# Chunked state-space layer followed by a selective-scan layer over image batches

A Trainium2 kernel in raw Bass, and a series of changes to it. Each change is traced through the code, then its result is given.

Each full pass over the slots runs the first layer for image b + 1 and the selective scan of image b, with every engine walking the same slot numbers in its own queue. The first layer splits 1024 tokens into NCH = 8 chunks. The tensor engine makes transposes, row sums, the B-by-C product and chunk outputs in eight named PSUM banks, the scalar engine copies the transposes and exponentiates the row sums, and the vector and GpSimd engines scale, add and normalise. Two-slot SBUF buffers such as xtok, yint, att and y0 are indexed by c % 2. Order across engines comes only from semaphores: a Signal counts a fixed number of increments per image, and `at(n, k)` turns image and step into the value waited for.

## The inputs

The reference program's inputs, by name, type and shape:

~~~text
x: float32 [16, 192, 32, 32]
L0_conv_in_proj_w: float32 [844, 192]
L0_conv_conv_w: float32 [448, 1, 3, 3]
L0_conv_conv_b: float32 [448]
L0_conv_dt_bias: float32 [12]
L0_conv_A_log: float32 [12]
L0_conv_D: float32 [12]
L0_conv_norm_w: float32 [384]
L0_conv_norm_b: float32 [384]
L0_conv_out_proj_w: float32 [192, 384]
L1_conv_W_proj: float32 [416, 192]
L1_conv_b_proj: float32 [416]
L1_conv_A_log: float32 [192, 16]
L1_conv_D: float32 [192]
L1_conv_dt_bias: float32 [192]
L1_conv_W_out: float32 [192, 192]
L1_conv_b_out: float32 [192]
~~~

## The kernel

This version passes the check below. Parts that the changes do not touch are left out, as marked.

~~~python
from contextlib import ExitStack
import concourse.bass as bass
from concourse import mybir
ALU = mybir.AluOpType
ACT = mybir.ActivationFunctionType
F32 = mybir.dt.float32
BF16 = mybir.dt.bfloat16
AX_X = mybir.AxisListType.X
P = 128
B, C, H, W = 16, 192, 32, 32
L = H * W
Q = 128
NCH = L // Q
CB_ = C - P
GROUP = 6
GEPS = 1e-5
LEPS = 1e-5
DI = 384
NS = 32
NH = 12
HD = 32
XM = DI // P
CONVD = DI + 2 * NS
PROJ0 = 2 * DI + 2 * NS + NH
ZD = DI + NH
HPB = 4
NRB = NH // HPB
MASKED = -1e30
S1 = 16
PROJ1 = 2 * C + 2 * S1
BLK = 32
SG = P // BLK
NG = S1 // SG
NB = C // BLK
WB = P // BLK
HALF = L // 2
CPH = HALF // Q
HU = NG * NB
UNITS = 2 * HU
SLOTS = UNITS
FILLS = 9
FILL_AT = (0, 0, 1, 1, 1, 1, 2, 2, 2)
FILL_COPY_AT = (0, 0, 1, 1, 2, 2, 2, 3, 3)
CONV_ORDER = (0, 3, 1, 2)
CONV_AT = (3, 5, 7, 10)
IM_AT = (2, 3, 4, 7)
IM_FILLS = (2, 6, 4, 9)
CONV_BANKS = ((6, 7), (4, 5), (6, 7), (4, 5))
BC_CONV = 1
PW = W + 1
TAPW = 6
IML = (H + 2) * PW + 1
IMB = (H // 2 + 2) * PW + 1
STAGE = IML + 2
BSTAGE = IMB + 2
SSD_AT = 13
SSD_LAST = 9
PRE_AT = SSD_AT + 2 * (NCH - 1) + SSD_LAST
P1_AT = (4, 4, 5, 7, 7, 8, 9, 10)
EARLY_AT = 42
END_AT = (37, 10)
END_STEPS = 4
COL_DB, COL_D, COL_BC = C, 2 * P, 2 * C
WCOLS = 2 * C + 2 * S1
PIECE = (0, 2)
MID = 1
P1_TILES = (("dA", 0), ("BC", 0), ("xA", 0), ("xdB", 0), ("xdB", 1), ("dA", 1), ("xA", 1), ("BC", 1))
K_BC, K_XA, K_MID, K_D2, K_X2 = 2, 3, 5, 6, 7
K_ALL = len(P1_TILES)
BC_STORE_AT, MID_STORE_AT, LAST_STORE_AT = 5, 6, 8
OUT_AT = 19
SLOTS_DU, DRING, WRING, HRING, CRING = 4, 3, 2, 3, 6
LEAD = 3
BATCH = 2
BATCHES = UNITS // BATCH
HALF_BATCHES = HU // BATCH
WIDE = NG * WB
WIDE_BATCHES = WIDE // BATCH
# ... lines 79 to 83 left out
def last_of_group(i0, g):
    return i0 + WIDE + (NB - WB) * (g + 1) - 1
def block_load(i):
    return i // HU * NB + unit(i)[1]
def decay_bank(i):
    if i < 8 or i >= 38:
        return i % 2
    return 6 + i % 2 if 31 <= i < 36 else None
DECAY_HOME = [i % DRING + 8 if decay_bank(i) is None else decay_bank(i) for i in range(UNITS)]
DECAY_BEFORE = [max((j for j in range(i - UNITS, i) if DECAY_HOME[j % UNITS] == DECAY_HOME[i])) for i in range(UNITS)]
LOADS = 2 * NB
FIRST_USE = [min(i for i in range(UNITS) if block_load(i) == j) for j in range(LOADS)]
LAST_USE = [max(i for i in range(UNITS) if block_load(i) == j) for j in range(LOADS)]
class Signal:
    def __init__(self, sem, per_image):
        self.sem, self.per_image = sem, per_image
    def at(self, n, k):
        return n * self.per_image + k
class Steps:
    def __init__(self, eng, raised, n):
        self.eng, self.raised, self.n, self.done = eng, raised, n, 0
    def __call__(self, ins):
        self.done += 1
        ins.then_inc(self.raised.sem, 1)
        self.eng.wait_ge(self.raised.sem, self.raised.at(self.n, self.done))
def build(nc, scratch, x_d, inw_d, cw_d, cb_d, dtb_d, alog0_d, d0_d, nw_d, nb_d, outw_d,
          wp_d, bp_d, alog1_d, d1_d, dtb1_d, wo_d, bo_d, out_d):
    with ExitStack() as ctx:
        def sb(name, shape, dt=F32):
            return ctx.enter_context(nc.sbuf_tensor(name, shape, dt))
        def sem(name):
            return ctx.enter_context(nc.semaphore(name))
        def sig(name, per_image):
            return Signal(sem(name), per_image)
        bank = [ctx.enter_context(nc.psum_tensor(f"bank{i}", [P, 512], F32)) for i in range(8)]
        B_GATE, B_OUT, B_YSUM = 0, 1, 2
        B_XY, B_CBT, B_STATE = 3, 4, 5
        B_LAST = ((6, 7), (0, 1))
        FILL_BANKS = (3, 4, 5)
        B_CSUM = 3
        ROW_BANKS = (6, 6, 7)
# ... lines 125 to 142 left out
        diag1b = sb("diag1b", [P, P])
        wcv = sb("wcv", [P, 8 * TAPW, BLK])
        cb = sb("cb", [P, XM + 1])
        cbx = sb("cbx", [P, XM])
        dtb = sb("dtb", [P, NH])
        aneg0 = sb("aneg0", [P, NH])
        dhead = sb("dhead", [P, NH])
        xd = sb("xd", [P, DI])
        nwc = sb("nwc", [P, XM])
        nbc = sb("nbc", [P, XM])
        aneg1 = sb("aneg1", [P, NG * NB])
        d1c = sb("d1c", [P, 2])
        boc = sb("boc", [P, 2])
        xa = sb("xa", [P, L])
# ... lines 157 to 190 left out
        def part(n):
            at[0] += n
            return ssd[:, at[0] - n:at[0]]
# ... lines 194 to 209 left out
        def decay_of(i):
            return dec[:, DECAY_HOME[i] - 8, :] if DECAY_HOME[i] >= 8 else bank[DECAY_HOME[i]][:, :]
# ... lines 212 to 214 left out
        bc_d = nc.dram_tensor("bc_rows", (2, S1, 2, HALF), F32, kind="Internal").ap()
# ... lines 216 to 254 left out
        wend_ready = sig("wend_ready", 1)
        xt_ps = sig("xt_ps", NCH)
        xt_copied = sig("xt_copied", NCH)
        cb_ps = sig("cb_ps", NCH)
        row_ps = sig("row_ps", NCH * NRB)
        row_exp = sig("row_exp", NCH * NRB)
        att_ready = sig("att_ready", NCH)
        xw_ready = sig("xw_ready", NCH - 1)
        state_ps = sig("state_ps", NCH - 1)
        inter_ps = sig("inter_ps", NCH - 1)
        state_ready = sig("state_ready", NCH - 1)
        yint_ready = sig("yint_ready", NCH - 1)
        xd_made = sig("xd_made", NCH - 1)
        yxd_ready = sig("yxd_ready", NCH)
        y_ps = sig("y_ps", NCH)
        y0_ready = sig("y0_ready", NCH)
        lve_ready = sig("lve_ready", NCH)
        lrs_ready = sig("lrs_ready", NCH)
        ynorm_ready = sig("ynorm_ready", NCH)
        yt_ps = sig("yt_ps", NCH)
# ... lines 275 to 308 left out
        block = ctx.enter_context(nc.Block())
        def bc(ap, shape):
            return ap.to_broadcast(shape)
        def chunk_at(s, stage):
            c, odd = divmod(s - SSD_AT - stage, 2)
            return c if not odd and 0 <= c < NCH else -1
        def passes(eng, run):
            run(-1, 1, False, False, True, True)
            run(0, 0, True, False, True, True)
            with eng.Fori(0, (B - 4) // 2) as i:
                run(2 * i + 1, 1, True, True, True, True)
                run(2 * i + 2, 0, True, True, True, True)
            run(B - 3, 1, True, True, True, True)
            run(B - 2, 0, True, True, True, False)
            run(B - 1, 1, True, True, False, False)
            run(B, 0, False, True, False, False)
# ... lines 325 to 362 left out
        def _(sp):
            n = [0]
            def load(dst, src):
                sp.dma_start(dst, src, allow_slow_non_contiguous=True).then_inc(s_wload, 16)
                n[0] += 1
            def load_x(k):
                sp.dma_start(xa[:, :], x_d[k, 0:P, :]).then_inc(x_loaded.sem, 16)
                sp.dma_start(xb[:, :], x_d[k, P:C, :]).then_inc(x_loaded.sem, 16)
# ... lines 371 to 386 left out
                load(cbx[(1 - q) * CB_:(2 - q) * CB_, :], cb_d[0:DI].rearrange("(m p) -> p m", p=P)[q * CB_:(q + 1) * CB_, :])
            load(cb[:, 0:XM], cb_d[0:DI].rearrange("(m p) -> p m", p=P))
            for h in range(2):
                load(cb[h * 2 * NS:(h + 1) * 2 * NS, XM:XM + 1], cb_d[DI:CONVD].rearrange("(p a) -> p a", a=1))
            load(dtb[:, :], dtb_d.partition_broadcast(P))
            load(aneg0[:, :], alog0_d.partition_broadcast(P))
            load(dhead[:, :], d0_d.partition_broadcast(P))
            load(nwc[:, :], nw_d.rearrange("(m p) -> p m", p=P))
            load(nbc[:, :], nb_d.rearrange("(m p) -> p m", p=P))
            for k in range(NB):
                for g in range(NG):
                    load(aneg1[:, g * NB + k:g * NB + k + 1], alog1_d[k * BLK:(k + 1) * BLK, g * SG:(g + 1) * SG])
            load(d1c[:, 0:1], d1_d[0:P].rearrange("(p a) -> p a", a=1))
# ... lines 400 to 419 left out
            def keep_rows(h):
                for w in range(2):
                    sp.dma_start(bc_d[h, :, w, :], bcm[w * S1:(w + 1) * S1, h, :]).then_inc(kept_bc.sem, 16)
            def read_block(j, par):
                hf, k = divmod(j, NB)
                src = kept[par, hf, k * BLK:(k + 1) * BLK, :, :].rearrange("d k t -> d (k t)").unsqueeze(1)
                dst = durep[:, j % SLOTS_DU, :, :].rearrange("p k t -> p (k t)")
                sp.dma_start(dst, bc(src, [BLK, SG, 2 * HALF])).then_inc(du_read[j % SLOTS_DU].sem, 16)
            def read_rows(hf, g):
                src = bc_d[hf, SG * g:SG * (g + 1), :, :].rearrange("n w t -> n (w t)").unsqueeze(0)
                dst = bcrep[:, g, :, :].rearrange("p w t -> p (w t)")
                sp.dma_start(dst, bc(src, [BLK, SG, 2 * HALF])).then_inc(bc_read[g].sem, 16)
            def reads(b, s, par, prev):
                if s == 0:
# ... lines 434 to 520 left out
        def _(pool):
            done = [0]
            def made_before(ins):
                done[0] += 1
                ins.then_inc(s_pool, 1)
                pool.wait_ge(s_pool, done[0])
            made_before(nc.gpsimd.memset(wt1b[CB_:P, :], 0.0))
            made_before(nc.gpsimd.memset(wt0b[CB_:P, :], 0.0))
            made_before(nc.gpsimd.memset(xnb[CB_:P, :], 0.0))
            nc.gpsimd.memset(boc[:, :], 0.0).then_inc(s_const, 1)
            pool.wait_ge(s_const, 1)
            made_before(nc.gpsimd.memset(xnb[CB_:CB_ + 2, :], 1.0))
            for t in (ident, identb, maskneg):
# ... lines 534 to 551 left out
            for t, off in ((ga[:, :], 0), (gb[0:CB_, :], P)):
# ... lines 553 to 555 left out
                made_before(nc.gpsimd.affine_select(out=v, in_=v, compare_op=ALU.is_ge, fill=0.0,
                                                    base=GROUP - 1 - off,
                                                    pattern=[[GROUP, 43], [0, GROUP]], channel_multiplier=-1))
            nc.gpsimd.memset(carry[:, :], 0.0).then_inc(s_const, 1)
            pool.wait_ge(s_const, 2)
            pool.wait_ge(s_prep, PREPS)
            def group_rstd(n, g):
                pool.wait_ge(gve_ready.sem, gve_ready.at(n, g + 1))
                nc.gpsimd.tensor_tensor(gr[:, :], gv[:, :], neghalf[:, :], ALU.pow).then_inc(grstd_ready.sem, 1)
            def scaled_x(n, c):
                pool.wait_ge(xt_copied.sem, xt_copied.at(n, c + 1))
                if c == 0:
                    pool.wait_ge(wend_ready.sem, wend_ready.at(n, 1))
                if c >= 2:
                    pool.wait_ge(state_ps.sem, state_ps.at(n, c - 1))
                nc.gpsimd.tensor_tensor(xw[:, c % 2, :].rearrange("p (h d) -> p h d", d=HD),
                                        xtok[:, c % 2, 0:DI].rearrange("p (h d) -> p h d", d=HD),
                                        bc(wend[:, c, :].unsqueeze(2), [P, NH, HD]), ALU.mult).then_inc(xw_ready.sem, 1)
            def plus_dx(n, c):
                by_head = xtok[:, c % 2, 0:DI].rearrange("p (h d) -> p h d", d=HD)
                factor = bc(dhead[:, :].unsqueeze(2), [P, NH, HD])
                if c == 0:
                    nc.gpsimd.tensor_tensor(yint[:, 0, :].rearrange("p (h d) -> p h d", d=HD), by_head, factor,
                                            ALU.mult).then_inc(yxd_ready.sem, 1)
                    return
                pool.wait_ge(yxd_ready.sem, yxd_ready.at(n, c))
                nc.gpsimd.tensor_tensor(xd[:, :].rearrange("p (h d) -> p h d", d=HD), by_head, factor,
                                        ALU.mult).then_inc(xd_made.sem, 1)
                pool.wait_ge(xd_made.sem, xd_made.at(n, c))
                pool.wait_ge(yint_ready.sem, yint_ready.at(n, c))
                nc.gpsimd.tensor_tensor(yint[:, c % 2, :], yint[:, c % 2, :], xd[:, :], ALU.add).then_inc(yxd_ready.sem, 1)
            def layer_rstd(n, c):
                pool.wait_ge(lve_ready.sem, lve_ready.at(n, c + 1))
                nc.gpsimd.tensor_tensor(lrs[:, c % 2:c % 2 + 1], lve[:, c % 2:c % 2 + 1], neghalf[:, 0:1],
                                        ALU.pow).then_inc(lrs_ready.sem, 1)
            def first_block(n, s):
                c = chunk_at(s, 1)
                if c >= 0:
                    if c < NCH - 1:
                        scaled_x(n, c)
                    else:
                        pool.wait_ge(xt_copied.sem, xt_copied.at(n, NCH))
                c = chunk_at(s, 2)
                if c >= 0:
                    plus_dx(n, c)
                c = chunk_at(s, 4)
                if c >= 0:
                    layer_rstd(n, c)
                if s == PRE_AT + 3:
                    group_rstd(n, 1)
            def second_half(n, s, par):
                for piece in (MID, 2):
                    if s == piece + 1:
                        pool.wait_ge(delta_ready.sem, delta_ready.at(n, piece + 1))
                        pool.wait_ge(p1_copied.sem, p1_copied.at(n, (K_MID, K_X2)[piece - 1]))
                        nc.gpsimd.tensor_tensor(u1[:, piece, :], delta[:, piece, :], xcm[:, piece, :], ALU.mult).then_inc(u1_later.sem, 1)
            def states_by_c(n, i, prev):
                hf, (g, k) = i // HU, unit(i)
                pool.wait_ge(scanned.sem, scanned.at(n, i + 1))
                if k == 0:
                    pool.wait_ge(bc_read[g].sem, bc_read[g].at(n, 16 * (hf + 1)))
                if i == last_of_group(0, 0):
                    pool.wait_ge(kept_bc.sem, kept_bc.at(n, 16 * 4))
                if i >= CRING or prev:
                    pool.wait_ge(y_sum_ps.sem, y_sum_ps.at(n, (i - CRING) // BATCH + 1))
                nc.gpsimd.tensor_tensor(hc[:, i % CRING, :], hst[:, i % HRING, :], bcrep[:, g, 1, :],
                                        ALU.mult).then_inc(hc_ready.sem, 1)
            def run(b, par, scan, end, first, more):
                for s in range(SLOTS if scan or first else 2):
                    if s < 2:
# ... lines 626 to 638 left out
        def _(act):
            nc.scalar.preload_act_table_set(EXP_LN)
            act.wait_ge(s_const, 2)
            for j, (_, n, kn, outs) in enumerate(jobs):
                act.wait_ge(s_wps, j + 1)
                for dst, s, w in outs:
                    src = bank[j % 8][0:kn, s:s + w]
                    nc.scalar.copy(dst, src).then_inc(s_wev, 1)
            act.wait_ge(s_wload, 16 * NLOADS)
            nc.scalar.activation(aneg0[:, :], aneg0[:, :], ACT.Exp).then_inc(s_wev, 1)
            nc.scalar.activation(aneg1[:, :], aneg1[:, :], ACT.Exp).then_inc(s_wev, 1)
            act.wait_ge(s_prep, PREPS)
            def staged(t, r0):
                return t[:, r0 * PW + 1:r0 * PW + 1 + 16 * PW].rearrange("p (r w) -> p r w", w=PW)[:, :, 0:W]
            def copy_conv(n, u):
                m = CONV_ORDER[u]
                act.wait_ge(conv_ps.sem, conv_ps.at(n, u + 1))
                for h in range(2):
                    t = slice(h * HALF, (h + 1) * HALF)
                    for q in range(2):
                        if m < XM:
                            r, r0 = slice(q * 64, q * 64 + 64), slice(h * 64, h * 64 + 64)
                            bias = cb if q == h else cbx
                            ins = nc.scalar.activation(xs[m][r, t], bank[CONV_BANKS[u][q]][r0, :], ACT.Silu, bias=bias[r0, m:m + 1])
                        else:
                            r = slice(64 * h + NS * q, 64 * h + NS * (q + 1))
                            ins = nc.scalar.activation((bs, cs_)[q][0:NS, t], bank[CONV_BANKS[u][h]][r, :], ACT.Silu,
                                                       bias=cb[r, XM:XM + 1])
                    ins.then_inc(conv_done.sem, 1)
                nc.scalar.preload_act_table_set(EXP_LN)
            def copy_fill(n, k):
                ps = bank[FILL_BANKS[k % 3]]
                act.wait_ge(fill_ps.sem, fill_ps.at(n, k + 1))
                if k == 6:
                    ins = nc.scalar.copy(dtx[:, :, :].rearrange("p c h -> p (c h)"), ps[:, 0:NCH * NH])
                elif k == 4:
                    ins = nc.scalar.copy(staged(bcst, 1), ps[:, :].rearrange("p (r w) -> p r w", w=W))
                elif k == 5:
                    r = 17 * PW + 1
                    nc.scalar.copy(bcst[0:64, r:r + W], ps[0:64, 0:W])
                    ins = nc.scalar.copy(bcst[64:P, 1:W + 1], ps[64:P, 0:W])
                else:
                    m, h = FILL_TILES[k]
                    if m == 2:
                        act.wait_ge(im_landed[0].sem, im_landed[0].at(n, 16 * 8))
                    ins = nc.scalar.copy(staged(stage[m % 2], 1 + 16 * h), ps[:, :].rearrange("p (r w) -> p r w", w=W))
                ins.then_inc(fill_copied.sem, 1)
# ... lines 686 to 694 left out
                                               bias=ncs[:, c, h:h + 1])
                ins.then_inc(row_exp.sem, 1)
            def first_block(n, s, step, par, last, again):
                for k, at in enumerate(FILL_COPY_AT):
                    if s == at:
                        copy_fill(n, k)
                for u, at in enumerate(CONV_AT):
                    if s == at + 1:
                        copy_conv(n, u)
                if s == 4:
                    act.wait_ge(dtx_ready.sem, dtx_ready.at(n, 1))
                    step(nc.scalar.activation(dte[:, :, :], dtx[:, :, :], ACT.Abs))
                    nc.scalar.activation(dte[:, :, :], dte[:, :, :], ACT.Exp, scale=-1.0).then_inc(dte_ready.sem, 1)
                    act.wait_ge(dte_ready.sem, dte_ready.at(n, 1))
                    nc.scalar.activation(dtl[:, :, :], dte[:, :, :], ACT.Ln, bias=1.0).then_inc(dtl_ready.sem, 1)
                if s == 6:
                    act.wait_ge(csum_ready.sem, csum_ready.at(n, 1))
                    nc.scalar.activation(lndt[:, :, :], lndt[:, :, :], ACT.Ln).then_inc(lndt_ready.sem, 1)
                    nc.scalar.activation(cexp[:, :, :, :], csum[:, :, :, :], ACT.Exp).then_inc(cexp_ready.sem, 1)
                    nc.scalar.activation(wend[:, :, :], wend[:, :, :], ACT.Exp).then_inc(wexp_ready.sem, 1)
                c = chunk_at(s, 2)
                if c >= 0:
                    exp_rows(n, c, 1)
                c = chunk_at(s, 6)
                if c >= 0:
                    act.wait_ge(yt_ps.sem, yt_ps.at(n, c + 1))
                    if c >= 2:
                        act.wait_ge(o0_ps.sem, o0_ps.at(n, c - 1))
                    for m in range(XM):
                        ins = nc.scalar.activation(yzt[:, c % 2, m, :], bank[B_CBT][:, (m + 1) * Q:(m + 2) * Q],
                                                   ACT.Identity, bias=nbc[:, m:m + 1], scale=nwc[:, m:m + 1])
                    ins.then_inc(yt_made.sem, 1)
                c = chunk_at(s, 2)
                if c >= 0:
                    exp_rows(n, c, 2)
                c = chunk_at(s, 1)
                if c >= 0:
                    exp_rows(n, c, 0)
                    act.wait_ge(xt_ps.sem, xt_ps.at(n, c + 1))
                    if c >= 2:
                        act.wait_ge(xw_ready.sem, xw_ready.at(n, c - 1))
                        act.wait_ge(state_ps.sem, state_ps.at(n, c - 1))
                        act.wait_ge(yxd_ready.sem, yxd_ready.at(n, c - 1))
                    nc.scalar.copy(xtok[:, c % 2, :], bank[B_XY][:, :]).then_inc(xt_copied.sem, 1)
                for k in range(K_ALL):
                    if s == PRE_AT + P1_AT[k] + 1:
                        copy_projected(n, k, last)
                if s == PRE_AT + 5:
                    softplus_parts(n, 0, step)
# ... lines 744 to 788 left out
            def copy_wide(n, hf):
                act.wait_ge(y_sum_ps.sem, y_sum_ps.at(n, HALF_BATCHES * hf + WIDE_BATCHES))
                nc.scalar.copy(y1a[:, :], bank[B_YSUM][:, :]).then_inc(y1_copied.sem, 1)
            def copy_rest(n, hf):
                r = slice(hf * CB_, (hf + 1) * CB_)
                act.wait_ge(y_sum_ps.sem, y_sum_ps.at(n, HALF_BATCHES * (hf + 1)))
                nc.scalar.copy(y1b[r, :], bank[B_YSUM][r, :]).then_inc(y1_copied.sem, 1)
            def finish(n, s, h, par):
                j = s - END_AT[h]
                t = slice(h * HALF, (h + 1) * HALF)
                if j == 1:
                    act.wait_ge(o1_ps.sem, o1_ps.at(n, 2 * h + 1))
                    nc.scalar.activation(x1a[par][:, t], bank[B_LAST[h][0]][:, :], ACT.Identity,
                                         bias=boc[:, 0:1]).then_inc(out_ready.sem, 1)
                if j == 3:
                    act.wait_ge(o1_ps.sem, o1_ps.at(n, 2 * h + 2))
                    nc.scalar.activation(x1b[par][:, t], bank[B_LAST[h][1]][0:CB_, :], ACT.Identity,
                                         bias=boc[0:CB_, 1:2]).then_inc(out_ready.sem, 1)
            def run(b, par, scan, end, first, more):
                step = Steps(act, act_steps, b + 1)
                mid_step = Steps(act, act_mid_steps, b)
# ... lines 810 to 834 left out
        def _(dve):
            dve.wait_ge(s_const, 2)
            nc.vector.tensor_reduce(sel[:, :], ident[:, :].rearrange("p (c n) -> p c n", n=SG), AX_X, ALU.add).then_inc(s_prep, 1)
            nc.vector.tensor_reduce(eye, ident[:, :].rearrange("p (g c) -> p c g", c=BLK), AX_X, ALU.add).then_inc(s_prep, 1)
            dve.wait_ge(s_wload, 16 * NLOADS)
            dve.wait_ge(s_prep, 2)
            wv = wcv[:, :, :].rearrange("p (f b) c -> p f b c", f=2)
            taps = [BLK, 24, BLK]
            for r in range(4):
                rows = slice(r * BLK, (r + 1) * BLK)
                for off, tap in ((0, r % 2), (1, 2)):
                    if off == 0 or r % 2:
                        w = cwr[rows, :, :].rearrange("p b t -> p (b t)")[:, tap::3]
                        nc.vector.tensor_tensor(wv[rows, off, :, :], bc(eye[rows, :].unsqueeze(1), taps),
                                                bc(w.unsqueeze(2), taps), ALU.mult).then_inc(s_prep, 1)
            dve.wait_ge(s_wev, copies[-1] + 2)
            nc.vector.tensor_scalar(diag1a[:, :], ident[:, :], d1c[:, 0:1], None, ALU.mult).then_inc(s_prep, 1)
            nc.vector.tensor_scalar(diag1b[:, :], ident[:, :], d1c[:, 1:2], None, ALU.mult).then_inc(s_prep, 1)
            nc.vector.tensor_scalar(aneg0[:, :], aneg0[:, :], -1.0, None, ALU.mult).then_inc(s_prep, 1)
            nc.vector.tensor_scalar(aneg1[:, :], aneg1[:, :], -1.0, None, ALU.mult).then_inc(s_prep, 1)
            dve.wait_ge(s_prep, PREPS)
            def channel_stats(t, k, n, h):
                return nc.vector.bn_stats(st[0:n, k, h, :], t[:, h * HALF:(h + 1) * HALF])
            def channel_moments():
                nc.vector.memset(spare[:, :], 0.0)
                nc.vector.bn_aggr(mv[:, 0, :], st[:, 0, :, :].rearrange("p a s -> p (a s)")).then_inc(stats_ready.sem, 1)
                nc.vector.bn_aggr(mv[0:CB_, 1, :], st[0:CB_, 1, :, :].rearrange("p a s -> p (a s)")).then_inc(stats_ready.sem, 1)
            def group_deviation(n, g, step):
# ... lines 863 to 865 left out
                step(nc.vector.tensor_tensor(gd[:, :], gd[:, :], gd[:, :], ALU.mult))
                nc.vector.tensor_tensor(gq[:, :], gd[:, :], mv[:, :, 1], ALU.add).then_inc(gdev_ready.sem, 1)
            def group_variance(n, g):
                dve.wait_ge(gvar_ps.sem, gvar_ps.at(n, g + 1))
                nc.vector.tensor_scalar(gv[:, :], bank[4][:, 2:4], 1.0 / GROUP, GEPS, ALU.mult, ALU.add).then_inc(gve_ready.sem, 1)
            def normalise_groups(n, g, ta, tb):
                dve.wait_ge(grstd_ready.sem, grstd_ready.at(n, g + 1))
                nc.vector.tensor_scalar(xna[:, :], ta, gm[:, 0:1], gr[:, 0:1], ALU.subtract, ALU.mult).then_inc(xn_ready.sem, 1)
                nc.vector.tensor_scalar(xnb[0:CB_, :], tb, gm[0:CB_, 1:2], gr[0:CB_, 1:2],
                                        ALU.subtract, ALU.mult).then_inc(xn_ready.sem, 1)
            def softplus(v, e, l, u, out, step):
                step(nc.vector.tensor_scalar(u, e, 1.0, None, ALU.add))
# ... lines 878 to 880 left out
            def carry_state(n, c, step):
# ... lines 882 to 886 left out
                step(nc.vector.tensor_tensor(sv, sv, bc(cexp[0:NS, 1, c, :].unsqueeze(2), [NS, NH, HD]), ALU.mult))
                nc.vector.tensor_tensor(state[0:NS, :], state[0:NS, :], bank[B_STATE][0:NS, 0:DI], ALU.add).then_inc(state_ready.sem, 1)
            def from_state(n, c):
                dve.wait_ge(inter_ps.sem, inter_ps.at(n, c))
                nc.vector.tensor_tensor(yint[:, c % 2, :].rearrange("p (h d) -> p h d", d=HD),
                                        bank[B_STATE][:, 0:DI].rearrange("p (h d) -> p h d", d=HD),
                                        bc(cexp[:, 0, c, :].unsqueeze(2), [P, NH, HD]), ALU.mult).then_inc(yint_ready.sem, 1)
            def chunk_output(n, c, step):
                dve.wait_ge(y_ps.sem, y_ps.at(n, c + 1))
                if c >= 2:
                    dve.wait_ge(yt_ps.sem, yt_ps.at(n, c - 1))
                dve.wait_ge(yxd_ready.sem, yxd_ready.at(n, c + 1))
                nc.vector.tensor_tensor(y0[:, c % 2, :], yint[:, c % 2, :], bank[B_XY][:, 0:DI], ALU.add).then_inc(y0_ready.sem, 1)
                dve.wait_ge(y0_ready.sem, y0_ready.at(n, c + 1))
                step(nc.vector.bn_stats(lst[:, c % 2, :], y0[:, c % 2, :]))
                nc.vector.memset(spare[:, :], 0.0)
                step(nc.vector.bn_aggr(lmv[:, c % 2, :], lst[:, c % 2, :]))
                nc.vector.tensor_scalar(lve[:, c % 2:c % 2 + 1], lmv[:, c % 2, 1:2], LEPS, None, ALU.add).then_inc(lve_ready.sem, 1)
            def normalise(n, c):
                dve.wait_ge(lrs_ready.sem, lrs_ready.at(n, c + 1))
                nc.vector.tensor_scalar(y0[:, c % 2, :], y0[:, c % 2, :], lmv[:, c % 2, 0:1], lrs[:, c % 2:c % 2 + 1],
                                        ALU.subtract, ALU.mult).then_inc(ynorm_ready.sem, 1)
            def attention(n, c):
                dve.wait_ge(row_exp.sem, row_exp.at(n, NRB * (c + 1)))
                dve.wait_ge(cb_ps.sem, cb_ps.at(n, c + 1))
                a = att[:, c % 2, :, :]
                nc.vector.tensor_tensor(a, a, bc(bank[B_CBT][:, 0:Q].unsqueeze(1), [P, NH, Q]), ALU.mult).then_inc(att_ready.sem, 1)
            def gate(n, c):
                dve.wait_ge(yt_made.sem, yt_made.at(n, c + 1))
                dve.wait_ge(z_ps.sem, z_ps.at(n, c + 1))
                yz = yzt[:, c % 2, :, :].rearrange("p m q -> p (m q)")
                nc.vector.tensor_tensor(yz, yz, bank[B_GATE][:, 0:DI], ALU.mult).then_inc(gated.sem, 1)
            def residual(n, c, par):
                dve.wait_ge(o0_ps.sem, o0_ps.at(n, c + 1))
                t = slice(c * Q, (c + 1) * Q)
                nc.vector.tensor_tensor(x1a[par][:, t], bank[B_OUT][:, 0:Q], xa[:, t], ALU.add).then_inc(x1_ready.sem, 1)
                nc.vector.tensor_tensor(x1b[par][:, t], bank[B_OUT][0:CB_, Q:2 * Q], xb[:, t], ALU.add).then_inc(x1_ready.sem, 1)
            def first_block_soon(n, s, step, par, last, again):
                if s == 0:
# ... lines 926 to 928 left out
                if s == 3:
                    dve.wait_ge(fill_copied.sem, fill_copied.at(n, 7))
                    nc.vector.tensor_tensor(dtx[:, :, :], dtx[:, :, :], bc(dtb[:, :].unsqueeze(1), [P, NCH, NH]),
                                            ALU.add).then_inc(dtx_ready.sem, 1)
                if s == 5:
                    dve.wait_ge(dtl_ready.sem, dtl_ready.at(n, 1))
                    step(softplus(dtx[:, :, :], dte[:, :, :], dtl[:, :, :], dtu[:, :, :], dt0[:, :, :], step))
                    nc.vector.tensor_tensor(da0[:, :, :], dt0[:, :, :], bc(aneg0[:, :].unsqueeze(1), [P, NCH, NH]),
                                            ALU.mult).then_inc(da_ready.sem, 1)
                if s == 6:
                    step(nc.vector.tensor_scalar(lndt[:, :, :], dt0[:, :, :], TINY, None, ALU.max))
# ... lines 940 to 943 left out
                if s == 8:
                    dve.wait_ge(lndt_ready.sem, lndt_ready.at(n, 1))
                    nc.vector.tensor_tensor(ncs[:, :, :], lndt[:, :, :], csum[:, 0, :, :], ALU.subtract).then_inc(ncs_ready.sem, 1)
                    dve.wait_ge(wexp_ready.sem, wexp_ready.at(n, 1))
                    nc.vector.tensor_tensor(wend[:, :, :], wend[:, :, :], dt0[:, :, :], ALU.mult).then_inc(wend_ready.sem, 1)
                c = chunk_at(s, 3)
                if 0 <= c < NCH - 1:
# ... lines 951 to 1062 left out
        def _(pe):
# ... lines 1064 to 1071 left out
            def mm(out, lhsT, rhs, start, stop):
                return nc.tensor.matmul(out, lhsT, rhs, start=start, stop=stop, skip_group_check=True)
# ... lines 1074 to 1078 left out
            def group_means(n, g):
                pe.wait_ge(stats_ready.sem, stats_ready.at(n, 2 * g + 2))
                group_sum(bank[4 - g][:, 0:2], (mv[:, 0, 0:1], mv[:, 1, 0:1])).then_inc(gmean_ps.sem, 1)
            def group_variances(n, g):
                pe.wait_ge(gdev_ready.sem, gdev_ready.at(n, g + 1))
                group_sum(bank[4][:, 2:4], (gq[:, 0:1], gq[:, 1:2])).then_inc(gvar_ps.sem, 1)
# ... lines 1085 to 1109 left out
            def windows(v, p0):
                return v[:, p0:p0 + 16 * PW].rearrange("p (r w) -> p r w", w=PW)[:, :, 0:W]
# ... lines 1112 to 1137 left out
            def rows(n, c, r):
                ps = bank[ROW_BANKS[r]]
                for k in range(HPB):
                    h = HPB * r + k
                    nc.tensor.matmul(ps[:, k * Q:(k + 1) * Q], bc(csum[:, 0, c, h:h + 1], [P, P]), ident[:, :],
                                     start=(k == 0), stop=False, is_transpose=True, skip_group_check=True)
                mm(ps[:, :].rearrange("p (h q) -> p h q", q=Q), identb[:, :],
                   bc(maskneg[:, :].unsqueeze(1), [P, HPB, Q]), False, True).then_inc(row_ps.sem, 1)
            def transposed_x(n, c):
                t = slice(c * Q, (c + 1) * Q)
                if c == CPH:
                    pe.wait_ge(conv_done.sem, conv_done.at(n, 2 * len(CONV_ORDER)))
                if c >= 2:
                    pe.wait_ge(y0_ready.sem, y0_ready.at(n, c - 1))
                for m in range(XM):
                    nc.tensor.transpose(bank[B_XY][:, m * P:(m + 1) * P], xs[m][:, t], ident[:, :])
                nc.tensor.transpose(bank[B_XY][:, DI:DI + P], bs[:, t], ident[:, :]).then_inc(xt_ps.sem, 1)
            def b_by_c(n, c):
                t = slice(c * Q, (c + 1) * Q)
                if c >= 1:
                    pe.wait_ge(att_ready.sem, att_ready.at(n, c))
                if c >= 2:
                    pe.wait_ge(yt_made.sem, yt_made.at(n, c - 1))
                mm(bank[B_CBT][:, 0:Q], bs[:, t], cs_[:, t], True, True).then_inc(cb_ps.sem, 1)
            def own_state(n, c):
                pe.wait_ge(xw_ready.sem, xw_ready.at(n, c + 1))
                if c >= 1:
                    pe.wait_ge(yint_ready.sem, yint_ready.at(n, c))
                mm(bank[B_STATE][:, 0:DI], xtok[:, c % 2, DI:DI + P], xw[:, c % 2, :], True, True).then_inc(state_ps.sem, 1)
            def from_state(n, c):
                pe.wait_ge(state_ready.sem, state_ready.at(n, c))
                mm(bank[B_STATE][:, 0:DI], cs_[:, c * Q:(c + 1) * Q], state[:, :], True, True).then_inc(inter_ps.sem, 1)
            def chunk_output(n, c):
                t = slice(c * Q, (c + 1) * Q)
                if c < NCH - 1:
                    pe.wait_ge(xt_copied.sem, xt_copied.at(n, c + 2))
                else:
                    pe.wait_ge(y0_ready.sem, y0_ready.at(n, c))
                pe.wait_ge(att_ready.sem, att_ready.at(n, c + 1))
                for h in range(NH):
                    ins = mm(bank[B_XY][:, h * HD:(h + 1) * HD], att[:, c % 2, h, :],
                             xtok[:, c % 2, h * HD:(h + 1) * HD], h == 0, h == NH - 1)
                ins.then_inc(y_ps.sem, 1)
            def transposed_y(n, c):
                pe.wait_ge(ynorm_ready.sem, ynorm_ready.at(n, c + 1))
                if c + 1 < NCH:
                    pe.wait_ge(att_ready.sem, att_ready.at(n, c + 2))
                if c >= 1:
                    pe.wait_ge(yt_made.sem, yt_made.at(n, c))
                for m in range(XM):
                    ins = nc.tensor.transpose(bank[B_CBT][:, (m + 1) * Q:(m + 2) * Q],
                                              y0[:, c % 2, m * P:(m + 1) * P], ident[:, :])
                ins.then_inc(yt_ps.sem, 1)
# ... lines 1191 to 1208 left out
            def first_block(n, s, again):
                for k, at in enumerate(FILL_AT):
                    if s == at:
                        if k == 0 and again is not None:
                            pe.wait_ge(p1_copied.sem, p1_copied.at(n - 1, K_ALL))
                        fill(n, k)
                for u, at in enumerate(CONV_AT):
                    if s == at:
                        conv(n, u)
                if s == 6:
                    pe.wait_ge(da_ready.sem, da_ready.at(n, 1))
                    pe.wait_ge(fill_copied.sem, fill_copied.at(n, 7))
                    w = NCH * NH
                    mm(bank[B_CSUM][:, 0:w], upper[:, :], da0[:, :, :].rearrange("p c h -> p (c h)"), True, True)
                    mm(bank[B_CSUM][:, w:2 * w], ones[:, :], da0[:, :, :].rearrange("p c h -> p (c h)"), True, True).then_inc(cs_ps.sem, 1)
                c = chunk_at(s, 0)
                if c >= 0:
                    if c == 0:
                        pe.wait_ge(csum_ready.sem, csum_ready.at(n, 1))
                        pe.wait_ge(conv_done.sem, conv_done.at(n, 2 * len(CONV_ORDER)))
                    if c >= 1:
                        pe.wait_ge(row_exp.sem, row_exp.at(n, NRB * c - 1))
                    rows(n, c, 0)
                c = chunk_at(s, 2)
                if c >= 0:
                    b_by_c(n, c)
                for stage, job in ((2, own_state), (6, gate), (8, projected), (0, transposed_x)):
                    c = chunk_at(s, stage)
                    if c >= 0 and (stage != 2 or c < NCH - 1):
                        job(n, c)
                c = chunk_at(s, 1)
                if c >= 0:
                    if c >= 1:
                        from_state(n, c)
                    pe.wait_ge(row_exp.sem, row_exp.at(n, NRB * c + 1))
                    rows(n, c, 1)
                for stage, job in ((3, chunk_output), (5, transposed_y)):
                    if chunk_at(s, stage) >= 0:
                        job(n, chunk_at(s, stage))
                if c >= 0:
                    if c >= 1:
                        pe.wait_ge(row_exp.sem, row_exp.at(n, NRB * c))
                    rows(n, c, 2)
                if s == PRE_AT + 1:
                    group_means(n, 1)
                if s == PRE_AT + 2:
                    group_variances(n, 1)
                for k in range(len(P1_AT)):
                    if s == PRE_AT + P1_AT[k]:
                        if k == 0:
                            pe.wait_ge(xn_ready.sem, xn_ready.at(n, 4))
                        if k == 3 and again is not None:
                            pe.wait_ge(out_ready.sem, out_ready.at(n - 1, 2))
                        if k >= 5:
                            pe.wait_ge(p1_copied.sem, p1_copied.at(n, (1, 3, 4)[k - 5]))
                        project(n, k)
            def project(n, k):
# ... lines 1266 to 1269 left out
                mm(o[0:w, :], wt1a[:, c0:c0 + w], xna[:, t], True, False)
                mm(o[0:w, :], wt1b[:, c0:c0 + w], xnb[:, t], False, True).then_inc(p1_ps.sem, 1)
            def start_rest(n, hf):
                r = slice(hf * CB_, (hf + 1) * CB_)
# ... lines 1274 to 1276 left out
            def sum_states(n, k, prev):
# ... lines 1278 to 1288 left out
                ins.then_inc(y_sum_ps.sem, 1)
            def finish(n, s, h, par):
                j = s - END_AT[h]
                if not 0 <= j < END_STEPS:
                    return
                r = slice(h * CB_, (h + 1) * CB_)
                t = slice(h * HALF, (h + 1) * HALF)
                m, late = divmod(j, 2)
                w, x1 = (P, CB_)[m], (x1a, x1b)[m]
                c = slice(m * P, m * P + w)
                o = bank[B_LAST[h][m]][0:w, :]
                if not late:
                    mm(o, ident[0:w, 0:w], x1[par][:, t], True, False).then_inc(x1_ps.sem, 1)
                else:
                    pe.wait_ge(x1_ps.sem, x1_ps.at(n, 2 * h + m + 1))
                    pe.wait_ge(y1_copied.sem, y1_copied.at(n, 2 * (h + 1)))
                    mm(o, wo1a[:, c], y1a[:, :], False, False)
                    mm(o, wo1b[r, c], y1b[r, :], False, True).then_inc(o1_ps.sem, 1)
            def run(b, par, scan, end, first, more):
                for s in range(SLOTS if scan or first else END_AT[1] + END_STEPS):
# ... lines 1309 to 1323 left out
                            pe.wait_ge(out_ready.sem, out_ready.at(b - 1, 4))
                    if scan:
                        if first and s == END_AT[0]:
                            pe.wait_ge(row_exp.sem, row_exp.at(b + 1, NRB * NCH))
                        if s == END_AT[0]:
                            pe.wait_ge(scanned.sem, scanned.at(b, 36))
                        finish(b, s, 0, par)
                    if first:
                        first_block(b + 1, s, end if scan else None)
                    if more and s == EARLY_AT + 1:
                        pe.wait_ge(p1_copied.sem, p1_copied.at(b + 1, 2))
                        group_means(b + 2, 0)
                    if more and s == EARLY_AT + 2:
                        group_variances(b + 2, 0)
            group_means(0, 0)
            group_variances(0, 0)
            passes(pe, run)
EXP_LN = "natural_log_exp_and_others"
NLOADS = 65
PREPS = 12
DVE_STEPS = 35
DVE_EARLY_STEPS = 4
ACT_STEPS = 2
DVE_MID_STEPS = 6
ACT_MID_STEPS = 2
FILL_TILES = {0: (0, 0), 1: (0, 1), 2: (1, 0), 3: (1, 1), 7: (2, 0), 8: (2, 1)}
TINY = 1.1754944e-38
_INS = [("x", (B, C, L)), ("L0_conv_in_proj_w", (PROJ0, C)), ("L0_conv_conv_w", (CONVD, 9)),
# ... lines 1352 to 1356 left out
def kernel(**inputs):
# ... lines 1358 to 1363 left out
    for name, shape in _INS:
        a = _np.ascontiguousarray(inputs[name]).reshape(shape)
        arrays[f"in_{name}_dram"] = a
        args.append(nc.dram_tensor(f"in_{name}_dram", shape, _mybir.dt.from_np(a.dtype), kind="ExternalInput").ap())
    args.append(nc.dram_tensor("out_0_dram", (B, C, L), _mybir.dt.float32, kind="ExternalOutput").ap())
    scratch = nc.dram_tensor("scratch", (2, 2, C, L), _mybir.dt.float32, kind="Internal").ap()
# ... lines 1370 to 1373 left out
~~~

## The check

Each version is built for the chip and then run in the instruction-level simulator with its race detector on. The run must end, and the outputs must be finite and agree with the reference within bounds. A version can fail by a data race (a PSUM bank conflict among them), a semaphore race, a deadlock, NaN or inf, wrong values, a read of memory that it has not written, or a refusal by the build. The simulator fills memory that was never written with NaN and refuses most reads of bytes that still belong to an earlier tile.

## Change 1, to the kernel above

~~~diff
--- before.py
+++ after.py
@@ -146,8 +146,8 @@
         cbx = sb("cbx", [P, XM])
         dtb = sb("dtb", [P, NH])
         aneg0 = sb("aneg0", [P, NH])
-        dhead = sb("dhead", [P, NH])
-        xd = sb("xd", [P, DI])
+        dcol = sb("dcol", [P, XM])
+        diagd = sb("diagd", [P, XM, P])
         nwc = sb("nwc", [P, XM])
         nbc = sb("nbc", [P, XM])
         aneg1 = sb("aneg1", [P, NG * NB])
@@ -264,8 +264,6 @@
         inter_ps = sig("inter_ps", NCH - 1)
         state_ready = sig("state_ready", NCH - 1)
         yint_ready = sig("yint_ready", NCH - 1)
-        xd_made = sig("xd_made", NCH - 1)
-        yxd_ready = sig("yxd_ready", NCH)
         y_ps = sig("y_ps", NCH)
         y0_ready = sig("y0_ready", NCH)
         lve_ready = sig("lve_ready", NCH)
@@ -390,7 +388,8 @@
                 load(cb[h * 2 * NS:(h + 1) * 2 * NS, XM:XM + 1], cb_d[DI:CONVD].rearrange("(p a) -> p a", a=1))
             load(dtb[:, :], dtb_d.partition_broadcast(P))
             load(aneg0[:, :], alog0_d.partition_broadcast(P))
-            load(dhead[:, :], d0_d.partition_broadcast(P))
+            for h in range(NH):
+                load(dcol[(h % 4) * HD:(h % 4 + 1) * HD, h // 4:h // 4 + 1], d0_d[h:h + 1].partition_broadcast(HD))
             load(nwc[:, :], nw_d.rearrange("(m p) -> p m", p=P))
             load(nbc[:, :], nb_d.rearrange("(m p) -> p m", p=P))
             for k in range(NB):
@@ -571,19 +570,6 @@
                 nc.gpsimd.tensor_tensor(xw[:, c % 2, :].rearrange("p (h d) -> p h d", d=HD),
                                         xtok[:, c % 2, 0:DI].rearrange("p (h d) -> p h d", d=HD),
                                         bc(wend[:, c, :].unsqueeze(2), [P, NH, HD]), ALU.mult).then_inc(xw_ready.sem, 1)
-            def plus_dx(n, c):
-                by_head = xtok[:, c % 2, 0:DI].rearrange("p (h d) -> p h d", d=HD)
-                factor = bc(dhead[:, :].unsqueeze(2), [P, NH, HD])
-                if c == 0:
-                    nc.gpsimd.tensor_tensor(yint[:, 0, :].rearrange("p (h d) -> p h d", d=HD), by_head, factor,
-                                            ALU.mult).then_inc(yxd_ready.sem, 1)
-                    return
-                pool.wait_ge(yxd_ready.sem, yxd_ready.at(n, c))
-                nc.gpsimd.tensor_tensor(xd[:, :].rearrange("p (h d) -> p h d", d=HD), by_head, factor,
-                                        ALU.mult).then_inc(xd_made.sem, 1)
-                pool.wait_ge(xd_made.sem, xd_made.at(n, c))
-                pool.wait_ge(yint_ready.sem, yint_ready.at(n, c))
-                nc.gpsimd.tensor_tensor(yint[:, c % 2, :], yint[:, c % 2, :], xd[:, :], ALU.add).then_inc(yxd_ready.sem, 1)
             def layer_rstd(n, c):
                 pool.wait_ge(lve_ready.sem, lve_ready.at(n, c + 1))
                 nc.gpsimd.tensor_tensor(lrs[:, c % 2:c % 2 + 1], lve[:, c % 2:c % 2 + 1], neghalf[:, 0:1],
@@ -593,11 +579,6 @@
                 if c >= 0:
                     if c < NCH - 1:
                         scaled_x(n, c)
-                    else:
-                        pool.wait_ge(xt_copied.sem, xt_copied.at(n, NCH))
-                c = chunk_at(s, 2)
-                if c >= 0:
-                    plus_dx(n, c)
                 c = chunk_at(s, 4)
                 if c >= 0:
                     layer_rstd(n, c)
@@ -734,7 +715,6 @@
                     if c >= 2:
                         act.wait_ge(xw_ready.sem, xw_ready.at(n, c - 1))
                         act.wait_ge(state_ps.sem, state_ps.at(n, c - 1))
-                        act.wait_ge(yxd_ready.sem, yxd_ready.at(n, c - 1))
                     nc.scalar.copy(xtok[:, c % 2, :], bank[B_XY][:, :]).then_inc(xt_copied.sem, 1)
                 for k in range(K_ALL):
                     if s == PRE_AT + P1_AT[k] + 1:
@@ -847,6 +827,8 @@
                         w = cwr[rows, :, :].rearrange("p b t -> p (b t)")[:, tap::3]
                         nc.vector.tensor_tensor(wv[rows, off, :, :], bc(eye[rows, :].unsqueeze(1), taps),
                                                 bc(w.unsqueeze(2), taps), ALU.mult).then_inc(s_prep, 1)
+            for m in range(XM):
+                nc.vector.tensor_scalar(diagd[:, m, :], ident[:, :], dcol[:, m:m + 1], None, ALU.mult).then_inc(s_prep, 1)
             dve.wait_ge(s_wev, copies[-1] + 2)
             nc.vector.tensor_scalar(diag1a[:, :], ident[:, :], d1c[:, 0:1], None, ALU.mult).then_inc(s_prep, 1)
             nc.vector.tensor_scalar(diag1b[:, :], ident[:, :], d1c[:, 1:2], None, ALU.mult).then_inc(s_prep, 1)
@@ -895,8 +877,12 @@
                 dve.wait_ge(y_ps.sem, y_ps.at(n, c + 1))
                 if c >= 2:
                     dve.wait_ge(yt_ps.sem, yt_ps.at(n, c - 1))
-                dve.wait_ge(yxd_ready.sem, yxd_ready.at(n, c + 1))
-                nc.vector.tensor_tensor(y0[:, c % 2, :], yint[:, c % 2, :], bank[B_XY][:, 0:DI], ALU.add).then_inc(y0_ready.sem, 1)
+                if c == 0:
+                    ins = nc.vector.tensor_copy(y0[:, 0, :], bank[B_XY][:, 0:DI])
+                else:
+                    dve.wait_ge(yint_ready.sem, yint_ready.at(n, c))
+                    ins = nc.vector.tensor_tensor(y0[:, c % 2, :], yint[:, c % 2, :], bank[B_XY][:, 0:DI], ALU.add)
+                ins.then_inc(y0_ready.sem, 1)
                 dve.wait_ge(y0_ready.sem, y0_ready.at(n, c + 1))
                 step(nc.vector.bn_stats(lst[:, c % 2, :], y0[:, c % 2, :]))
                 nc.vector.memset(spare[:, :], 0.0)
@@ -1173,10 +1159,12 @@
                     pe.wait_ge(xt_copied.sem, xt_copied.at(n, c + 2))
                 else:
                     pe.wait_ge(y0_ready.sem, y0_ready.at(n, c))
+                for m in range(XM):
+                    mm(bank[B_XY][:, m * P:(m + 1) * P], xs[m][:, t], diagd[:, m, :], m == 0, False)
                 pe.wait_ge(att_ready.sem, att_ready.at(n, c + 1))
                 for h in range(NH):
                     ins = mm(bank[B_XY][:, h * HD:(h + 1) * HD], att[:, c % 2, h, :],
-                             xtok[:, c % 2, h * HD:(h + 1) * HD], h == 0, h == NH - 1)
+                             xtok[:, c % 2, h * HD:(h + 1) * HD], False, h == NH - 1)
                 ins.then_inc(y_ps.sem, 1)
             def transposed_y(n, c):
                 pe.wait_ge(ynorm_ready.sem, ynorm_ready.at(n, c + 1))
@@ -1339,8 +1327,8 @@
             group_variances(0, 0)
             passes(pe, run)
 EXP_LN = "natural_log_exp_and_others"
-NLOADS = 65
-PREPS = 12
+NLOADS = 76
+PREPS = 15
 DVE_STEPS = 35
 DVE_EARLY_STEPS = 4
 ACT_STEPS = 2
~~~

The change drops plus_dx and its semaphores, and adds the D term by matmuls of xs[m] with diagd into bank[B_XY] inside chunk_output. Two things are to be checked: whether the start flags let the diagd and att products add up in bank[B_XY], and whether the remaining waits keep xtok and yint from being overwritten before their last readers finish.

The three products of `xs[m][:, t]` with `diagd[:, m, :]` cover columns 0 to 383 of bank 3, with start only at `m == 0`. By the Trainium skill's page on PSUM that flag clears the written bits of the whole bank in the quadrants written, so m = 1 and 2 overwrite and set their bits. All 12 att products have start False, find set bits and add. The xt_copied wait, or y0_ready for c = 7, stands ahead and frees the bank. Act's copies follow its wait for s_prep at 12 + 3 = 15, so diagd is complete.

The xtok slot of chunk c was last read for chunk c - 2. Act still waits for xw_ready and state_ps at c - 1, and xt_ps comes after `transposed_x` waited for `y0_ready.at(n, c - 1)`, which covers the att products. The tensor engine passes that wait in slot 13 + 2c, before `from_state` raises inter_ps in slot 14 + 2c. Thus the vector engine rewrites yint after chunk c - 2 was read. `chunk_output` waits for yint_ready at c, and chunk 0 reads no yint.

Verdict: it passes the check.

Result: the version passed the check.

## Change 2, to the kernel above

This one passes the check and is taken as given; a later change starts from it.

~~~diff
--- before.py
+++ after.py
@@ -57,8 +57,8 @@
 SSD_LAST = 9
 PRE_AT = SSD_AT + 2 * (NCH - 1) + SSD_LAST
 P1_AT = (4, 4, 5, 7, 7, 8, 9, 10)
-EARLY_AT = 42
-END_AT = (37, 10)
+EARLY_AT = 41
+END_AT = (38, 10)
 END_STEPS = 4
 COL_DB, COL_D, COL_BC = C, 2 * P, 2 * C
 WCOLS = 2 * C + 2 * S1
@@ -698,15 +698,15 @@
                 for k, at in enumerate(FILL_COPY_AT):
                     if s == at:
                         copy_fill(n, k)
-                for u, at in enumerate(CONV_AT):
-                    if s == at + 1:
-                        copy_conv(n, u)
                 if s == 4:
                     act.wait_ge(dtx_ready.sem, dtx_ready.at(n, 1))
                     step(nc.scalar.activation(dte[:, :, :], dtx[:, :, :], ACT.Abs))
                     nc.scalar.activation(dte[:, :, :], dte[:, :, :], ACT.Exp, scale=-1.0).then_inc(dte_ready.sem, 1)
                     act.wait_ge(dte_ready.sem, dte_ready.at(n, 1))
                     nc.scalar.activation(dtl[:, :, :], dte[:, :, :], ACT.Ln, bias=1.0).then_inc(dtl_ready.sem, 1)
+                for u, at in enumerate(CONV_AT):
+                    if s == at + 1:
+                        copy_conv(n, u)
                 if s == 6:
                     act.wait_ge(csum_ready.sem, csum_ready.at(n, 1))
                     nc.scalar.activation(lndt[:, :, :], lndt[:, :, :], ACT.Ln).then_inc(lndt_ready.sem, 1)
@@ -1327,9 +1327,10 @@
                             pe.wait_ge(row_exp.sem, row_exp.at(b + 1, NRB * NCH))
                         if s == END_AT[0]:
                             pe.wait_ge(scanned.sem, scanned.at(b, 36))
-                        finish(b, s, 0, par)
                     if first:
                         first_block(b + 1, s, end if scan else None)
+                    if scan:
+                        finish(b, s, 0, par)
                     if more and s == EARLY_AT + 1:
                         pe.wait_ge(p1_copied.sem, p1_copied.at(b + 1, 2))
                         group_means(b + 2, 0)
~~~

## Change 3, to the kernel above

~~~diff
--- before.py
+++ after.py
@@ -578,7 +578,6 @@
                     nc.gpsimd.tensor_tensor(yint[:, 0, :].rearrange("p (h d) -> p h d", d=HD), by_head, factor,
                                             ALU.mult).then_inc(yxd_ready.sem, 1)
                     return
-                pool.wait_ge(yxd_ready.sem, yxd_ready.at(n, c))
                 nc.gpsimd.tensor_tensor(xd[:, :].rearrange("p (h d) -> p h d", d=HD), by_head, factor,
                                         ALU.mult).then_inc(xd_made.sem, 1)
                 pool.wait_ge(xd_made.sem, xd_made.at(n, c))
~~~

The change removes the GpSimd wait on yxd_ready that stood before the multiply into xd in plus_dx. Two things are to be checked: whether the previous chunk's add has read xd before the next multiply overwrites it, and whether yxd_ready still reaches each count only after the yint write it stands for.

For c >= 1 `plus_dx` multiplies into the single buffer xd, waits for xd_made and yint_ready, and adds xd into yint; that add raises yxd_ready to c + 1. Chunk 1 runs in slot 17 and chunk 2 in slot 19. Between them GpSimd waits for lve_ready at 1, xt_copied at 3 and state_ps at 1. The first two lead back to yxd_ready at 1, which is chunk 0's multiply, and the third to chunk 0's own_state. The xd_made wait covers chunk 1's multiply, the instruction before the add. No wait covers the add itself, so chunk 2's multiply writes xd unordered against chunk 1's read.

The adds stay in queue order, each behind its own yint_ready wait, and each raises yxd_ready when its write of yint is done. There are still 8 increments per image, so that place holds.

The Trainium skill's GPSIMD page has each core finish its share, on the same 16 partitions, before it starts the next instruction, so by that page a chip would not be harmed. The check's race detector wants a semaphore, and xd is a data race.

Verdict: it fails with a data race.

Result: the version failed with a data race.

~~~text
RaceCondition: Single-core race (core 0)
WRITE(xd) without proper synchronization with prior op READ(xd) which is Pool instruction #42, but this WRITE is only synchronized with Pool instructions through #41.
Prior Instruction I-1019 :  PL TensorTensor wait:S[yint_ready]>=1 out=[dt.float32@ssd_set+5248:[[7168, 128], [1, 384]]] in=[dt.float32@ssd_set+5248:[[7168, 128], [1, 384]], dt.float32@xd_set:[[384, 128], [1, 384]]] op=AluOpType.add  update:S[yxd_ready]++1
Current Instruction I-1025 :  PL TensorTensor out=[dt.float32@xd_set:[[384, 128], [1, 384]]] in=[dt.float32@ssd_set+3072:[[7168, 128], [1, 384]], dt.float32@dhead_set:[[12, 128], [1, 12], [0, 32]]] op=AluOpType.mult  update:S[xd_made]++1
~~~

## Change 4, on top of change 1

~~~diff
--- before.py
+++ after.py
@@ -258,6 +258,7 @@
         cb_ps = sig("cb_ps", NCH)
         row_ps = sig("row_ps", NCH * NRB)
         row_exp = sig("row_exp", NCH * NRB)
+        cb_masked = sig("cb_masked", NCH)
         att_ready = sig("att_ready", NCH)
         xw_ready = sig("xw_ready", NCH - 1)
         state_ps = sig("state_ps", NCH - 1)
@@ -1209,6 +1210,9 @@
                     w = NCH * NH
                     mm(bank[B_CSUM][:, 0:w], upper[:, :], da0[:, :, :].rearrange("p c h -> p (c h)"), True, True)
                     mm(bank[B_CSUM][:, w:2 * w], ones[:, :], da0[:, :, :].rearrange("p c h -> p (c h)"), True, True).then_inc(cs_ps.sem, 1)
+                c = chunk_at(s, 2)
+                if c >= 0:
+                    b_by_c(n, c)
                 c = chunk_at(s, 0)
                 if c >= 0:
                     if c == 0:
@@ -1217,9 +1221,6 @@
                     if c >= 1:
                         pe.wait_ge(row_exp.sem, row_exp.at(n, NRB * c - 1))
                     rows(n, c, 0)
-                c = chunk_at(s, 2)
-                if c >= 0:
-                    b_by_c(n, c)
                 for stage, job in ((2, own_state), (6, gate), (8, projected), (0, transposed_x)):
                     c = chunk_at(s, stage)
                     if c >= 0 and (stage != 2 or c < NCH - 1):
~~~

The change declares a signal cb_masked and moves b_by_c ahead of rows(n, c, 0) in the tensor engine's first_block. Two things are to be checked: whether b_by_c's waits on att_ready and yt_made can be met by work issued before rows(n, c, 0), and whether the kernel is complete with cb_masked neither raised nor waited on and fits the semaphores available.

`b_by_c` for chunk c is issued in slot 15 + 2c, now ahead of rows for chunk c + 1. Its `att_ready.at(n, c)` comes from attention of chunk c - 1, which needs row_exp at 3c and cb_ps at c. Those rows were issued through slot 12 + 2c, and that product in slot 13 + 2c. `yt_made.at(n, c - 1)` comes from Act's copies of chunk c - 2 in slot 15 + 2c, fed by transposes of slot 14 + 2c; exp_rows ahead of them uses rows of slot 14 + 2c. The rows now behind `b_by_c` feed Act's slot 16 + 2c. Both waits are met by earlier work, and they end the vector and scalar reads of bank 4, while rows for r = 0 write bank 6.

`sig("cb_masked", NCH)` only wraps a new semaphore; no then_inc or wait_ge names it. Attention is still released by cb_ps, raised once per chunk, 8 per image. The version it starts from had dropped two signals from the kernel above, so one more leaves the total one lower, within the 256 of a NeuronCore.

Verdict: it passes the check.

Result: the version passed the check.

## Change 5, on top of change 2

~~~diff
--- before.py
+++ after.py
@@ -593,11 +593,6 @@
                 if c >= 0:
                     if c < NCH - 1:
                         scaled_x(n, c)
-                    else:
-                        pool.wait_ge(xt_copied.sem, xt_copied.at(n, NCH))
-                c = chunk_at(s, 2)
-                if c >= 0:
-                    plus_dx(n, c)
                 c = chunk_at(s, 4)
                 if c >= 0:
                     layer_rstd(n, c)
@@ -698,6 +693,9 @@
                 for k, at in enumerate(FILL_COPY_AT):
                     if s == at:
                         copy_fill(n, k)
+                for u, at in enumerate(CONV_AT):
+                    if s == at + 1:
+                        copy_conv(n, u)
                 if s == 4:
                     act.wait_ge(dtx_ready.sem, dtx_ready.at(n, 1))
                     step(nc.scalar.activation(dte[:, :, :], dtx[:, :, :], ACT.Abs))
~~~

The change removes the GpSimd call of plus_dx and the last chunk's xt_copied wait, and adds a copy_conv loop before the step-4 activations while the later loop stays. Two things are to be checked: whether yxd_ready reaches the counts that chunk_output and the xtok copy wait for, and whether conv_done rises per image by the amount its waits assume.

Every increment of yxd_ready stands in `plus_dx`, whose only printed call is removed, so the count stays at 0. `chunk_output` of chunk 0 still waits for `yxd_ready.at(n, c + 1)` and could never pass. It stands behind y_ps, whose matmuls are issued in slot 16, so the fault at the second place comes first.

`copy_conv` raises conv_done once per h, so four tiles give the 8 of `2 * len(CONV_ORDER)`. Two loops now call it: 4 increments per tile, 16 per image. Counts 1 and 2, which stand for tile 0, come from the first call alone. In slot 4 Act issues the first call, then Abs, Exp and Ln, then the second call, whose conv_ps wait is already met and which reads bank 6 again.

The tensor engine's da_ready wait in slot 6 leads back through dtl_ready to that Ln, not past it. In slot 7 it issues conv for u = 2, whose `CONV_BANKS` entry is (6, 7). Nothing orders this write of bank 6 after the second call's read of the same quadrants, a PSUM bank conflict.

Verdict: it fails with a data race.

Result: the version failed with a data race.

~~~text
PsumBankConflict: PSUM bank conflict (core 0): PE WRITE(bank6) and the earlier Activation READ(bank6) both use PSUM bank 6, partitions 0-31, and nothing orders them: the earlier instruction is Activation instruction #60 and engine PE is only synchronized with Activation instructions through #59. Two engines may not access one 2048-byte PSUM bank within the same 32-partition quadrant at the same time, reads included and whether or not their bytes overlap (here partitions 0-63 on Activation and 0-127 on PE): the bank is one single-ported RAM per partition and the hardware does not arbitrate. On trn2 the NEFF runs to completion and NRT reports TRAINIUM_NC_ERROR_TYPE_PSUM_COLLISION (NRT_EXEC_COMPLETED_WITH_ERR, code 1004), a colliding read can return corrupted data and a colliding Activation or DVE write is mostly dropped; measured for every pairing of a PE write, an Activation read or write and a DVE read or write in one block, clean across quadrants and across banks. Order the two with a semaphore wait, or put them on different banks. (neuron-cc's scheduler fences such pairs, in a pass concourse does not run; Tile serializes the accesses to each PSUM bank.)
[cut]
~~~

## Change 6, on top of change 1

~~~diff
--- before.py
+++ after.py
@@ -264,6 +264,8 @@
         inter_ps = sig("inter_ps", NCH - 1)
         state_ready = sig("state_ready", NCH - 1)
         yint_ready = sig("yint_ready", NCH - 1)
+        xd_made = sig("xd_made", NCH - 1)
+        yxd_ready = sig("yxd_ready", NCH)
         y_ps = sig("y_ps", NCH)
         y0_ready = sig("y0_ready", NCH)
         lve_ready = sig("lve_ready", NCH)
@@ -1209,6 +1211,9 @@
                     w = NCH * NH
                     mm(bank[B_CSUM][:, 0:w], upper[:, :], da0[:, :, :].rearrange("p c h -> p (c h)"), True, True)
                     mm(bank[B_CSUM][:, w:2 * w], ones[:, :], da0[:, :, :].rearrange("p c h -> p (c h)"), True, True).then_inc(cs_ps.sem, 1)
+                c = chunk_at(s, 2)
+                if c >= 0:
+                    b_by_c(n, c)
                 c = chunk_at(s, 0)
                 if c >= 0:
                     if c == 0:
@@ -1217,9 +1222,6 @@
                     if c >= 1:
                         pe.wait_ge(row_exp.sem, row_exp.at(n, NRB * c - 1))
                     rows(n, c, 0)
-                c = chunk_at(s, 2)
-                if c >= 0:
-                    b_by_c(n, c)
                 for stage, job in ((2, own_state), (6, gate), (8, projected), (0, transposed_x)):
                     c = chunk_at(s, stage)
                     if c >= 0 and (stage != 2 or c < NCH - 1):
~~~

The change declares the signals xd_made and yxd_ready again and moves b_by_c ahead of rows(n, c, 0) in the tensor engine's first_block. Two things are to be checked: whether no engine waits on xd_made or yxd_ready without an instruction that raises it, and whether b_by_c's waits on att_ready and yt_made can be met by work issued before rows(n, c, 0).

The version it starts from declares neither xd_made nor yxd_ready, so no line of it can name them: plus_dx, Act's wait before the xtok copy and the vector engine's wait in `chunk_output` are all gone. Of lines that name them the change adds only the two `sig` lines. Both counts stay at 0 and nothing waits for them. The number of semaphores returns to that of the kernel above.

`b_by_c` for chunk c stands in slot 15 + 2c, beside rows for chunk c + 1. For c >= 1 it waits for attention of chunk c - 1, which needs that chunk's three row groups, issued through slot 12 + 2c, and its product, issued in slot 13 + 2c. For c >= 2 it waits for yt_made at c - 1, raised by Act in slot 15 + 2c from transposes of slot 14 + 2c. Act reads the rows now issued later only in slot 16 + 2c, so neither wait depends on them. Chunk 0 needs neither wait: conv_done at 8, taken in slot 13, has already emptied bank 4. One product per chunk keeps cb_ps at 8 per image.

Verdict: it passes the check.

Result: the version passed the check.
